# A change to a kernel

A Trainium2 kernel in raw Bass. Each change is traced through the code before it is run; then its result is given, and at the end why.

## The inputs

From the reference program:

~~~python
kernel_name = 'mk_flamingo_gated_d1_seqx_r8_2be15c'
~~~

The reference program's inputs, by name, type and shape:

~~~text
x: float32 [8, 128, 128]
ctx_1024: float32 [8, 128, 128]
g_xattn: float32 [1]
g_ffn: float32 [1]
L0_xattn_Wq: float32 [128, 128]
L0_xattn_bq: float32 [128]
L0_xattn_Wkv: float32 [128, 256]
L0_xattn_bkv: float32 [256]
L0_xattn_Wout: float32 [128, 128]
L0_xattn_bout: float32 [128]
L0_ffn_Wg: float32 [8, 128]
L0_ffn_W1: float32 [8, 512, 128]
L0_ffn_b1: float32 [8, 512]
L0_ffn_Wo: float32 [128, 256]
L0_ffn_bo: float32 [128]
~~~

## The kernel

This version passes the check below.

~~~python
import concourse.bass as bass
from concourse import mybir
from contextlib import ExitStack
def flamingo_gated_block(nc, x, ctx_in, g_xattn, g_ffn, Wq, bq, Wkv, bkv, Wout, bout, Wg, W1, b1, Wo, bo, out):
    fp32, fp32r, u32 = mybir.dt.float32, mybir.dt.float32r, mybir.dt.uint32
    ALU, ACT, AX = mybir.AluOpType, mybir.ActivationFunctionType, mybir.AxisListType
    T, P, D = x.shape
    NH = 16
    HD = D // NH
    NG = 4
    HG = NH // NG
    GP = P // NG
    SCALE = float(HD) ** -0.5
    NE, H2, _ = W1.shape
    NC = H2 // P
    HH = H2 // 2
    PH = HH // NC
    LN_EPS, TOP_EPS = 1e-5, 1e-9
    T0 = 2
    RB = 4
    PAIRS = NE // 2
    es = ExitStack()
    with es:
        def sb(name, shape, dt=fp32):
            return es.enter_context(nc.sbuf_tensor(name, shape, dt))
        def sem(name):
            return es.enter_context(nc.semaphore(name))
        xs = sb("xs", [P, T, D])
        cs = sb("cs", [P, T, D])
        wq = sb("wq", [D, D])
        wkv = sb("wkv", [D, 2 * D])
        wout = sb("wout", [D, D])
        wo = sb("wo", [D, HH])
        wg = sb("wg", [NE, D])
        w1 = sb("w1", [P, NE, NC * D])
        b1s = sb("b1s", [P, NE, NC])
        bqk = sb("bqk", [D, 3])
        bvb = sb("bvb", [P, 2 * D])
        boutb = sb("boutb", [P, D])
        bob = sb("bob", [P, D])
        gates = sb("gates", [P, 2])
        ident = sb("ident", [P, P])
        head_mask = sb("head_mask", [P, HG])
        row_mask = sb("row_mask", [P, HG])
        ones_r = sb("ones_r", [P, NG, P], fp32r)
        group_mask = sb("group_mask", [P, NG])
        idle = sb("idle", [P, 512], mybir.dt.bfloat16)
        half_pow = sb("half_pow", [P, T])
        iota8 = sb("iota8", [P, NE])
        tanh_g = sb("tanh_g", [P, 2])
        wqk = sb("wqk", [D, 2, D])
        wv = sb("wv", [D, D])
        wout_t = sb("wout_t", [D, D])
        wo_t = sb("wo_t", [D, HH])
        woT = sb("woT", [P, 2, D])
        wgT = sb("wgT", [D, NE])
        bob_t = sb("bob_t", [P, D])
        stats = sb("stats", [P, T, 6])
        mv = sb("mv", [P, T, 2])
        var_eps = sb("var_eps", [P, T])
        rstd = sb("rstd", [P, T])
        xn = sb("xn", [P, 3, D])
        xcT = sb("xcT", [D, 2, 2 * P])
        qk = sb("qk", [D, 2, 2, P])
        qk_hi = sb("qk_hi", [D, 3, 2, P], fp32r)
        qk_lo = sb("qk_lo", [D, 3, 2, P], fp32r)
        q_hi_m = sb("q_hi_m", [D, 3, HG, P], fp32r)
        q_lo_m = sb("q_lo_m", [D, 3, HG, P], fp32r)
        k_hi_m = sb("k_hi_m", [D, 2, HG, P], fp32r)
        v_pad = sb("v_pad", [P, 3, NH, GP])
        neg_max = sb("neg_max", [P, 2, P])
        max_m = sb("max_m", [P, 2, HG, P], fp32r)
        probs = sb("probs", [P, 2, NG, HG * P])
        o_sb = sb("o_sb", [P, 2, NG, P])
        rden = sb("rden", [P, NH])
        att = sb("att", [P, 2, D])
        attT = sb("attT", [D, 2, P])
        x1 = sb("x1", [P, T, D])
        stats2 = sb("stats2", [P, 2, 6])
        mv2 = sb("mv2", [P, 2, 2])
        var2 = sb("var2", [P, 2])
        rstd2 = sb("rstd2", [P, 2])
        xn2 = sb("xn2", [P, 2, D])
        xn2T = sb("xn2T", [D, 2, P])
        x_hi = sb("x_hi", [D, T, P], fp32r)
        x_lo = sb("x_lo", [D, T, P], fp32r)
        lg = sb("lg", [P, T, NE])
        lmax = sb("lmax", [P, RB])
        lsub = sb("lsub", [P, RB, NE])
        pe8 = sb("pe8", [P, RB, NE])
        psum8 = sb("psum8", [P, RB])
        prec8 = sb("prec8", [P, RB])
        pr8 = sb("pr8", [P, RB, NE])
        top8 = sb("top8", [P, RB, 8])
        idx8 = sb("idx8", [P, RB, 8], u32)
        idxf = sb("idxf", [P, RB, 2])
        s2 = sb("s2", [P, RB])
        r2 = sb("r2", [P, RB])
        w2 = sb("w2", [P, RB, 2])
        eq8 = sb("eq8", [P, 2, RB, NE])
        comb = sb("comb", [P, T, NE])
        scomb = sb("scomb", [P, T])
        wsum = sb("wsum", [P, NE, NC])
        w_copy = sb("w_copy", [P, D])
        w1b = sb("w1b", [P, NE, NC])
        w_hi = sb("w_hi", [D, NE, H2], fp32r)
        w_lo = sb("w_lo", [D, NE, H2], fp32r)
        sig = sb("sig", [P, 3, 2, HH])
        gl = sb("gl", [P, NE - 1, HH])
        gacc = sb("gacc", [P, 2, HH])
        gsum = sb("gsum", [P, 2, HH])
        gb = sb("gb", [P, HH])
        bo_share = sb("bo_share", [P, RB, D])
        gT = sb("gT", [P, 2, 2, P])
        y = sb("y", [P, 2, D])
        ps = es.enter_context(nc.psum_tensor("ps", [P, 8, 512], fp32))
        MXB, SCB, PVB, AB, WB, OB = 0, 2, 4, 5, 6, 7
        d_x = [sem(f"d_x{n}") for n in range(2)]
        d_c = [sem(f"d_c{n}") for n in range(2)]
        d_w1 = [sem(f"d_w1_{n}") for n in range(4)]
        d_out = [sem(f"d_out{n}") for n in range(2)]
        d_g, d_wq, d_wkv, d_bqk, d_bv, d_bout, d_wout, d_wo, d_wg, d_bo, d_b1 = [
            sem(n) for n in ("d_g", "d_wq", "d_wkv", "d_bqk", "d_bv", "d_bout", "d_wout", "d_wo", "d_wg", "d_bo",
                             "d_b1")]
        (s_setup, s_AT, s_AP, s_MX, s_mT, s_SC, s_PV, s_OT, s_aT, s_OP, s_XT, s_RT, s_WT, s_FF, s_GT, s_WO) = [
            sem(n) for n in ("s_setup", "s_AT", "s_AP", "s_MX", "s_mT", "s_SC", "s_PV", "s_OT", "s_aT", "s_OP",
                             "s_XT", "s_RT", "s_WT", "s_FF", "s_GT", "s_WO")]
        (a_tanh, a_setup, a_xc, a_hi, a_exp, a_o, a_aT, a_xT, a_lg, a_re, a_wh, a_sum, a_sig, a_gT) = [
            sem(n) for n in ("a_tanh", "a_setup", "a_xc", "a_hi", "a_exp", "a_o", "a_aT", "a_xT", "a_lg", "a_re",
                             "a_wh", "a_sum", "a_sig", "a_gT")]
        (v_chain, v_masks, v_idle, v_wqk, v_bout, v_var, v_xres, v_xn, v_qk, v_v, v_lo, v_max, v_mm, v_at, v_x1, v_var2, v_xn2,
         v_x2, v_route, v_comb, v_b1, v_wo, v_wl, v_woT, v_ones, v_g, v_gb, v_gs, v_y) = [
            sem(n) for n in ("v_chain", "v_masks", "v_idle", "v_wqk", "v_bout", "v_var", "v_xres", "v_xn", "v_qk", "v_v", "v_lo",
                             "v_max", "v_mm", "v_at", "v_x1", "v_var2", "v_xn2", "v_x2", "v_route", "v_comb",
                             "v_b1", "v_wo", "v_wl", "v_woT", "v_ones", "v_g", "v_gb", "v_gs", "v_y")]
        (p_zero, p_ident, p_const, p_iota, p_rstd, p_km, p_qh, p_ql, p_rstd2, p_wa, p_acc, p_res, p_x1) = [
            sem(n) for n in ("p_zero", "p_ident", "p_const", "p_iota", "p_rstd", "p_km", "p_qh", "p_ql", "p_rstd2", "p_wa",
                             "p_acc", "p_res", "p_x1")]
        block = es.enter_context(nc.Block())
        def bc(ap, n):
            return ap.unsqueeze(2).to_broadcast([ap.shape[0], ap.shape[1], n])
        def rep(ap, n):
            return ap.unsqueeze(1).to_broadcast([ap.shape[0], n, ap.shape[1]])
        def logits_bank(t):
            return OB if t < T - 2 else WB
        def on(t):
            return 0 <= t < T
        BUSY = (9, 1, 3, 2, 1, 3, 5, 4, 3)
        LAST = T * PAIRS - 1
        LAST_ADDED = 3
        EARLY = 7
        ROUTE = {EARLY + 1: (2, 3), EARLY + 2: (4, 5), EARLY + 3: (6,), EARLY + 4: (7,), EARLY + 5: (8,),
                 EARLY + 6: (9, 10), EARLY + 7: (11,)}
        ROUTE_STAGES = 12
        steps = range(-2, T + 2)
        @block.sync
        def _(sp):
            xt = x.rearrange("t p d -> p t d")
            w1t = W1.rearrange("e (p c) d -> p e (c d)", c=NC)
            sp.dma_start(xs[:, 0:T0], xt[:, 0:T0]).then_inc(d_x[0], 16)
            sp.dma_start(wq[:, :], Wq).then_inc(d_wq, 16)
            sp.dma_start(bvb[:, :], bkv.partition_broadcast(P)).then_inc(d_bv, 16)
            sp.dma_start(xs[:, T0:T], xt[:, T0:T]).then_inc(d_x[1], 16)
            sp.dma_start(w1[:, 0:2, :], w1t[:, 0:2, :]).then_inc(d_w1[0], 16)
            sp.dma_start(boutb[:, :], bout.partition_broadcast(P)).then_inc(d_bout, 16)
            sp.dma_start(cs[:, T0:T], ctx_in.rearrange("t p d -> p t d")[:, T0:T]).then_inc(d_c[1], 16)
            sp.dma_start(b1s[:, :, :], b1.rearrange("e (p c) -> p e c", c=NC)).then_inc(d_b1, 16)
            sp.dma_start(wout[:, :], Wout).then_inc(d_wout, 16)
            sp.dma_start(bob[:, :], bo.partition_broadcast(P)).then_inc(d_bo, 16)
            sp.dma_start(wo[:, :], Wo).then_inc(d_wo, 16)
            sp.dma_start(wg[:, :], Wg).then_inc(d_wg, 16)
            for n in range(1, 4):
                sp.dma_start(w1[:, 2 * n:2 * n + 2, :], w1t[:, 2 * n:2 * n + 2, :]).then_inc(d_w1[n], 16)
            for t in range(T):
                sp.wait_ge(v_y, t + 1)
                sp.dma_start(out[t], y[:, t % 2, :]).then_inc(d_out[t % 2], 16)
            for n in range(2):
                sp.wait_ge(d_out[n], 16 * (T // 2))
        @block.gpsimd
        def _(pool):
            nc.gpsimd.memset(ident[:, :], 0.0).then_inc(p_zero, 1)
            pool.dma_start(gates[:, 0:1], g_xattn.partition_broadcast(P)).then_inc(d_g, 16)
            pool.dma_start(gates[:, 1:2], g_ffn.partition_broadcast(P)).then_inc(d_g, 16)
            pool.wait_ge(p_zero, 1)
            nc.gpsimd.affine_select(out=ident[:, :], in_=ident[:, :], compare_op=ALU.not_equal, fill=1.0, base=0,
                                    pattern=[[-1, P]], channel_multiplier=1).then_inc(p_ident, 1)
            nc.gpsimd.memset(half_pow[:, :], -0.5).then_inc(p_const, 1)
            pool.wait_ge(v_var, 1)
            pool.wait_ge(p_const, 1)
            nc.gpsimd.tensor_tensor(rstd[:, 0:T0], var_eps[:, 0:T0], half_pow[:, 0:T0], ALU.pow).then_inc(p_rstd, 1)
            nc.gpsimd.memset(v_pad[:, 0], 0.0).then_inc(p_const, 1)
            nc.gpsimd.memset(v_pad[:, 1:3], 0.0).then_inc(p_const, 1)
            nc.gpsimd.memset(neg_max[:, :, :], 0.0).then_inc(p_const, 1)
            pool.wait_ge(p_const, 4)
            nc.gpsimd.memset(v_pad[:, :, :, HD:HD + 1], 1.0).then_inc(p_const, 1)
            for e in range(NE):
                nc.gpsimd.memset(iota8[:, e:e + 1], float(e)).then_inc(p_iota, 1)
            def biased_w1(e):
                pool.wait_ge(v_b1, e + 1)
                w = w1[:, e, :].rearrange("p (c d) -> p c d", c=NC)
                nc.gpsimd.tensor_tensor(w, w, bc(w1b[:, e, :], D), ALU.add).then_inc(p_wa, 1)
            def masked(t):
                hm = bc(head_mask[:, :], P)
                if t == 0:
                    pool.wait_ge(v_masks, 1)
                pool.wait_ge(a_hi, t + 1)
                if t >= 2:
                    pool.wait_ge(s_MX, NG * (t - 1))
                nc.gpsimd.tensor_tensor(k_hi_m[:, t % 2], rep(qk_hi[:, t % 3, 1, :].bitcast(fp32), HG), hm,
                                        ALU.mult).then_inc(p_km, 1)
                if t >= 3:
                    pool.wait_ge(s_SC, NG * (t - 2))
                nc.gpsimd.tensor_tensor(q_hi_m[:, t % 3], rep(qk_hi[:, t % 3, 0, :].bitcast(fp32), HG), hm,
                                        ALU.mult).then_inc(p_qh, 1)
                pool.wait_ge(v_lo, t + 1)
                nc.gpsimd.tensor_tensor(q_lo_m[:, t % 3], rep(qk_lo[:, t % 3, 0, :].bitcast(fp32), HG), hm,
                                        ALU.mult).then_inc(p_ql, 1)
                if t == 0:
                    pool.wait_ge(v_var, 2)
                    nc.gpsimd.tensor_tensor(rstd[:, T0:T], var_eps[:, T0:T], half_pow[:, T0:T],
                                            ALU.pow).then_inc(p_rstd, 1)
            def expert_added(t, e):
                pool.wait_ge(v_g, NE * t + e + 1)
                if e > 1:
                    pool.wait_ge(p_acc, (NE - 3) * t + e - 1)
                nc.gpsimd.tensor_tensor(gacc[:, t % 2, :], gacc[:, t % 2, :], gl[:, e - 1, :],
                                        ALU.add).then_inc(p_acc, 1)
            def bias_residual(b):
                t = RB * b
                pool.wait_ge(v_route, ROUTE_STAGES * (b + 1))
                if b:
                    pool.wait_ge(p_res, 2 * b)
                nc.gpsimd.tensor_tensor(bo_share[:, :, :], rep(bob_t[:, :], RB), bc(scomb[:, t:t + RB], D),
                                        ALU.mult).then_inc(p_res, 1)
                pool.wait_ge(p_res, 2 * b + 1)
                nc.gpsimd.tensor_tensor(x1[:, t:t + RB, :], x1[:, t:t + RB, :], bo_share[:, :, :],
                                        ALU.add).then_inc(p_res, 1)
            for i in steps:
                if on(i + 2):
                    masked(i + 2)
                if on(i + 1):
                    biased_w1(i + 1)
                if i == -1:
                    pool.wait_ge(v_bout, 1)
                    nc.gpsimd.tensor_tensor(x1[:, :, :], xs[:, :, :], rep(boutb[:, :], T), ALU.add).then_inc(p_x1, 1)
                if i == T:
                    bias_residual(0)
                if i == T:
                    for e in range(1, 4):
                        expert_added(0, e)
                if on(i - 1):
                    t = i - 1
                    pool.wait_ge(v_var2, t + 1)
                    nc.gpsimd.tensor_tensor(rstd2[:, t % 2:t % 2 + 1], var2[:, t % 2:t % 2 + 1],
                                            half_pow[:, 0:1], ALU.pow).then_inc(p_rstd2, 1)
            for t in range(T):
                if t == RB:
                    bias_residual(1)
                for e in range(4 if t == 0 else 1, NE - 2 if t < T - 1 else LAST_ADDED + 1):
                    expert_added(t, e)
        @block.scalar
        def _(act):
            ct = ctx_in.rearrange("t p d -> p t d")
            act.dma_start(cs[:, 0:T0], ct[:, 0:T0]).then_inc(d_c[0], 16)
            act.dma_start(wkv[:, :], Wkv).then_inc(d_wkv, 16)
            act.dma_start(bqk[:, 0:1], bq.unsqueeze(1)).then_inc(d_bqk, 16)
            act.dma_start(bqk[:, 1:3], bkv.rearrange("(d two) -> d two", two=2)).then_inc(d_bqk, 16)
            act.wait_ge(d_g, 32)
            nc.scalar.activation(tanh_g[:, :], gates[:, :], ACT.Tanh).then_inc(a_tanh, 1)
            def row_sum(e, c):
                if c == 0:
                    act.wait_ge(d_w1[e // 2], 16)
                if e >= 1 or c >= 1:
                    act.wait_ge(a_sum, NC * e + c)
                nc.scalar.activation(w_copy[:, :], w1[:, e, D * c:D * (c + 1)], ACT.Copy,
                                     accum_out=wsum[:, e, c:c + 1]).then_inc(a_sum, 1)
            def exp(t, g):
                act.wait_ge(s_SC, NG * t + g + 1)
                if t >= 2:
                    act.wait_ge(s_PV, NG * (t - 2) + g + 1)
                nc.scalar.activation(probs[:, t % 2, g, :], ps[:, SCB + g % 2, :], ACT.Exp).then_inc(a_exp, 1)
            def logits_out(t):
                act.wait_ge(s_RT, t + 1)
                nc.scalar.copy(lg[:, t, :], ps[:, logits_bank(t), 0:NE]).then_inc(a_lg, 1)
            def router_exp(b):
                act.wait_ge(v_route, ROUTE_STAGES * b + 2)
                nc.scalar.activation(pe8[:, :, :], lsub[:, :, :], ACT.Sigmoid if b else ACT.Exp).then_inc(a_re, 1)
            def sigmoid(n):
                if n >= 3:
                    act.wait_ge(v_g, 2 * (n - 2))
                for k, e in enumerate(((0, 2),) if n < LAST else ((0, 1), (1, 2))):
                    act.wait_ge(s_FF, n + 1 + k)
                    b = 2 * (n % 3)
                    nc.scalar.activation(
                        sig[:, n % 3, e[0]:e[1], :].rearrange("p e (c h) -> p e c h", c=NC),
                        ps[:, b + e[0]:b + e[1], :].rearrange("p e (c h) -> p e c h", c=NC)[:, :, :, PH:P],
                        ACT.Sigmoid).then_inc(a_sig, 1)
            def hidden_out(t):
                act.wait_ge(s_GT, t + 1)
                if t >= 2:
                    act.wait_ge(s_WO, t - 1)
                nc.scalar.copy(gT[:, t % 2, :, :], ps[:, 6, 0:2 * P]).then_inc(a_gT, 1)
            for i in steps:
                if on(i + 2):
                    t = i + 2
                    act.wait_ge(s_AT, t + 1)
                    if t >= 2:
                        act.wait_ge(s_AP, t - 1)
                    nc.scalar.copy(xcT[:, t % 2, :], ps[:, AB, 0:2 * P]).then_inc(a_xc, 1)
                if on(i - 1):
                    t = i - 1
                    act.wait_ge(s_PV, NG * (t + 1))
                    if t >= 2:
                        act.wait_ge(s_OT, t - 1)
                    nc.scalar.copy(o_sb[:, t % 2, :, :], ps[:, PVB, :]).then_inc(a_o, 1)
                if 3 <= i < T + 1:
                    logits_out(i - 3)
                if i == T:
                    sigmoid(0)
                if on(i):
                    exp(i, 0)
                    exp(i, 1)
                if i > -2 and on(i + 2):
                    row_sum(i + 2, 0)
                if on(i + 2):
                    t = i + 2
                    act.wait_ge(v_qk, t + 1)
                    if t >= 3:
                        act.wait_ge(s_SC, NG * (t - 2))
                        act.wait_ge(p_ql, t - 2)
                    nc.scalar.copy(qk_hi[:, t % 3, :, :], qk[:, t % 2, :, :]).then_inc(a_hi, 1)
                if i > -2 and on(i + 2):
                    row_sum(i + 2, 1)
                if on(i):
                    act.wait_ge(s_WT, i + 1)
                    nc.scalar.copy(w_hi[:, i, :], ps[:, WB, :]).then_inc(a_wh, 1)
                if i == T:
                    sigmoid(1)
                    sigmoid(2)
                if on(i - 1):
                    t = i - 1
                    act.wait_ge(s_aT, t + 1)
                    if t >= 2:
                        act.wait_ge(s_OP, t - 1)
                    nc.scalar.copy(attT[:, t % 2, :], ps[:, OB, 0:P]).then_inc(a_aT, 1)
                if on(i):
                    exp(i, 2)
                if i > -2 and on(i + 2):
                    row_sum(i + 2, 2)
                if i > -2 and on(i + 2):
                    row_sum(i + 2, 3)
                if on(i):
                    exp(i, 3)
                if i == T - 2:
                    router_exp(0)
                if i == -2:
                    for c in range(NC):
                        row_sum(0, c)
                if i == T:
                    sigmoid(3)
                    sigmoid(4)
                if on(i - 2):
                    t = i - 2
                    act.wait_ge(s_XT, t + 1)
                    if t >= 2:
                        act.wait_ge(s_RT, t - 1)
                        act.wait_ge(v_x2, t - 1)
                    nc.scalar.copy(xn2T[:, t % 2, :], ps[:, OB, 0:P]).then_inc(a_xT, 1)
                if i == T:
                    sigmoid(5)
                if i == T + 1:
                    logits_out(T - 2)
                    sigmoid(6)
                    logits_out(T - 1)
                    hidden_out(0)
            for n in range(EARLY, T * PAIRS):
                sigmoid(n)
                if n % PAIRS == 2:
                    hidden_out(n // PAIRS - 1)
                if n == EARLY:
                    router_exp(1)
            hidden_out(T - 1)
        @block.vector
        def _(dve):
            chain = [0]
            def link(ins):
                chain[0] += 1
                ins.then_inc(v_chain, 1)
                dve.wait_ge(v_chain, chain[0])
            def statistics(n, tiles):
                dve.wait_ge(d_x[n], 16)
                for t in tiles:
                    last = nc.vector.bn_stats(stats[:, t, :], xs[:, t, :])
                link(last)
                for t in tiles:
                    last = nc.vector.bn_aggr(mv[:, t, :], stats[:, t, :])
                link(last)
                nc.vector.tensor_scalar(var_eps[:, tiles[0]:tiles[-1] + 1], mv[:, tiles[0]:tiles[-1] + 1, 1],
                                        LN_EPS, None, ALU.add).then_inc(v_var, 1)
            nc.vector.memset(idle[:, :], 0.0).then_inc(v_idle, 1)
            statistics(0, range(0, T0))
            dve.wait_ge(p_ident, 1)
            nc.vector.tensor_reduce(head_mask[:, :], ident[:, :].rearrange("p (g r d) -> p r g d", g=NG, r=HG),
                                    AX.XY, ALU.add)
            nc.vector.tensor_reduce(row_mask[:, :], ident[:, :].rearrange("p (g c) -> p c g", g=NG)[:, 0:HG, :],
                                    AX.X, ALU.add).then_inc(v_masks, 1)
            link(nc.vector.tensor_reduce(group_mask[:, :], ident[:, :].rearrange("p (g c) -> p g c", g=NG),
                                         AX.X, ALU.add))
            nc.vector.tensor_copy(ones_r[:, :, :], bc(group_mask[:, :], P)).then_inc(v_ones, 1)
            def bias_shares(e):
                dve.wait_ge(a_sum, NC * (e + 1))
                if e == 0:
                    dve.wait_ge(d_b1, 16)
                link(nc.vector.tensor_tensor(w1b[:, e, :], b1s[:, e, :], wsum[:, e, :], ALU.subtract))
                nc.vector.tensor_scalar(w1b[:, e, :], w1b[:, e, :], 1.0 / D, None, ALU.mult).then_inc(v_b1, 1)
            def normalized(t):
                if t in (0, T0):
                    dve.wait_ge(p_rstd, 1 + (t == T0))
                if t >= 3:
                    dve.wait_ge(s_AT, t - 2)
                nc.vector.tensor_scalar(xn[:, t % 3, :], xs[:, t, :], mv[:, t, 0:1], rstd[:, t:t + 1],
                                        ALU.subtract, ALU.mult).then_inc(v_xn, 1)
            def maxima(t, g):
                dve.wait_ge(s_MX, NG * t + g + 1)
                if g == 0 and t >= 2:
                    dve.wait_ge(s_mT, t - 1)
                if g == 0 and t == 0:
                    dve.wait_ge(p_const, 4)
                nc.vector.tensor_reduce(neg_max[:, t % 2, GP * g:GP * g + HG],
                                        ps[:, MXB + g % 2, :].rearrange("p (r j) -> p r j", r=HG),
                                        AX.X, ALU.max, negate=True).then_inc(v_max, 1)
            def route(b, stages):
                t0 = RB * b
                L = lg[:, t0:t0 + RB, :]
                for k in stages:
                    if k > 0:
                        dve.wait_ge(v_route, ROUTE_STAGES * b + k)
                    if k == 0:
                        dve.wait_ge(a_lg, t0 + RB)
                        last = nc.vector.tensor_reduce(lmax[:, :], L, AX.X, ALU.max)
                    elif k == 1:
                        last = nc.vector.tensor_tensor(lsub[:, :, :], L, bc(lmax[:, :], NE), ALU.subtract)
                    elif k == 2:
                        dve.wait_ge(a_re, b + 1)
                        if b:
                            link(nc.vector.tensor_scalar(lsub[:, :, :], pe8[:, :, :], -1.0, 1.0, ALU.mult, ALU.add))
                            link(nc.vector.reciprocal(lsub[:, :, :], lsub[:, :, :]))
                            link(nc.vector.tensor_tensor(pe8[:, :, :], pe8[:, :, :], lsub[:, :, :], ALU.mult))
                        last = nc.vector.tensor_reduce(psum8[:, :], pe8[:, :, :], AX.X, ALU.add)
                    elif k == 3:
                        last = nc.vector.reciprocal(prec8[:, :], psum8[:, :])
                    elif k == 4:
                        last = nc.vector.tensor_tensor(pr8[:, :, :], pe8[:, :, :], bc(prec8[:, :], NE), ALU.mult)
                    elif k == 5:
                        for n in range(RB):
                            last = nc.vector.max(top8[:, n, :], pr8[:, n, :])
                    elif k == 6:
                        for n in range(RB):
                            nc.vector.max_index(idx8[:, n, :], top8[:, n, :], pr8[:, n, :])
                        last = nc.vector.tensor_tensor(s2[:, :], top8[:, :, 0], top8[:, :, 1], ALU.add)
                    elif k == 7:
                        nc.vector.tensor_copy(idxf[:, :, :], idx8[:, :, 0:2])
                        last = nc.vector.tensor_scalar(s2[:, :], s2[:, :], TOP_EPS, None, ALU.add)
                    elif k == 8:
                        if b == 0:
                            dve.wait_ge(p_iota, NE)
                        for n in range(2):
                            nc.vector.tensor_tensor(eq8[:, n, :, :], rep(iota8[:, :], RB), bc(idxf[:, :, n], NE),
                                                    ALU.is_equal)
                        last = nc.vector.reciprocal(r2[:, :], s2[:, :])
                    elif k == 9:
                        last = nc.vector.tensor_tensor(w2[:, :, :], top8[:, :, 0:2], bc(r2[:, :], 2), ALU.mult)
                    elif k == 10:
                        nc.vector.tensor_tensor(scomb[:, t0:t0 + RB], w2[:, :, 0], w2[:, :, 1], ALU.add)
                        for n in range(2):
                            last = nc.vector.tensor_tensor(eq8[:, n, :, :], eq8[:, n, :, :], bc(w2[:, :, n], NE),
                                                           ALU.mult)
                    else:
                        last = nc.vector.tensor_tensor(comb[:, t0:t0 + RB, :], eq8[:, 0, :, :], eq8[:, 1, :, :],
                                                       ALU.add)
                    last.then_inc(v_route, 1)
            def gated(n):
                t = n // PAIRS
                if n in (0, RB * PAIRS):
                    dve.wait_ge(v_route, ROUTE_STAGES * (n // (RB * PAIRS) + 1))
                for e in (2 * (n % PAIRS), 2 * (n % PAIRS) + 1):
                    if n < LAST or e < NE - 1:
                        dve.wait_ge(a_sig, n + 1)
                    else:
                        dve.wait_ge(a_sig, n + 2)
                    if e == 0:
                        dst = gacc[:, t % 2, :]
                        if t >= 2:
                            dve.wait_ge(v_gs, t - 1)
                    else:
                        dst = gl[:, e - 1, :]
                        if t >= 1 and e < NE - 2:
                            dve.wait_ge(p_acc, (NE - 3) * (t - 1) + e)
                    h4 = ps[:, 2 * (n % 3) + e % 2, :].rearrange("p (c h) -> p c h", c=NC)
                    nc.vector.scalar_tensor_tensor(
                        dst.rearrange("p (c h) -> p c h", c=NC), h4[:, :, 0:PH], comb[:, t, e:e + 1],
                        sig[:, n % 3, e % 2, :].rearrange("p (c h) -> p c h", c=NC),
                        ALU.mult, ALU.mult).then_inc(v_g, 1)
                    if n == LAST and e == NE - 2:
                        dve.wait_ge(p_acc, (NE - 3) * t + LAST_ADDED)
                        dve.wait_ge(v_gb, T)
                        nc.vector.tensor_tensor(gb[:, :], gb[:, :], gacc[:, t % 2, :], ALU.add).then_inc(v_gb, 1)
                if n == LAST - 1 or (n < LAST and n % PAIRS == PAIRS - 1):
                    dve.wait_ge(v_g, 2 * (n + 1))
                    nc.vector.tensor_tensor(gb[:, :], gl[:, e - 2, :], gl[:, e - 1, :], ALU.add).then_inc(v_gb, 1)
            def experts_sum(t):
                if t >= 2:
                    dve.wait_ge(s_GT, t - 1)
                if t < T - 1:
                    dve.wait_ge(v_gb, t + 1)
                    dve.wait_ge(p_acc, (NE - 3) * (t + 1))
                    nc.vector.tensor_tensor(gsum[:, t % 2, :], gb[:, :], gacc[:, t % 2, :], ALU.add).then_inc(v_gs, 1)
                else:
                    dve.wait_ge(v_gb, T + 1)
                    link(nc.vector.tensor_tensor(gb[:, :], gb[:, :], gl[:, NE - 3, :], ALU.add))
                    dve.wait_ge(v_g, NE * T)
                    nc.vector.tensor_tensor(gsum[:, t % 2, :], gb[:, :], gl[:, NE - 2, :], ALU.add).then_inc(v_gs, 1)
            def result(t):
                if t % RB == 0:
                    dve.wait_ge(p_res, 2 * (t // RB + 1))
                dve.wait_ge(s_WO, t + 1)
                if t >= 2:
                    dve.wait_ge(d_out[t % 2], 16 * (t // 2))
                nc.vector.tensor_tensor(y[:, t % 2, :], ps[:, 7, 0:D], x1[:, t, :], ALU.add).then_inc(v_y, 1)
            normalized(0)
            normalized(1)
            dve.wait_ge(d_wq, 16)
            nc.vector.tensor_scalar(wqk[:, 0, :], wq[:, :], SCALE, None, ALU.mult)
            dve.wait_ge(d_wkv, 16)
            kv = wkv[:, :].rearrange("p (d two) -> p two d", two=2)
            nc.vector.tensor_copy(wqk[:, 1, :], kv[:, 0, :])
            nc.vector.tensor_copy(wv[:, :], kv[:, 1, :]).then_inc(v_wqk, 1)
            dve.wait_ge(d_bqk, 32)
            link(nc.vector.tensor_scalar(bqk[:, 0:1], bqk[:, 0:1], SCALE, None, ALU.mult))
            for i in steps:
                if i == 1:
                    dve.wait_ge(s_setup, 1)
                    nc.vector.tensor_copy(woT[:, :, :], ps[:, OB, 0:2 * P].rearrange("p (k d) -> p k d", k=2))
                    nc.vector.tensor_copy(wgT[:, :], ps[:, OB, 2 * P:2 * P + NE]).then_inc(v_woT, 1)
                if on(i + 1):
                    maxima(i + 1, 0)
                    maxima(i + 1, 1)
                if on(i - 1):
                    t = i - 1
                    dve.wait_ge(s_OT, t + 1)
                    o = ps[:, OB, :].rearrange("p (h c) -> p h c", c=GP)
                    if t >= 2:
                        dve.wait_ge(s_aT, t - 1)
                    link(nc.vector.reciprocal(rden[:, :], o[:, :, HD]))
                    nc.vector.tensor_tensor(att[:, t % 2, :].rearrange("p (h c) -> p h c", c=HD), o[:, :, 0:HD],
                                            bc(rden[:, :], HD), ALU.mult).then_inc(v_at, 1)
                if i == T - 2:
                    route(0, range(0, 2))
                if i == T - 1:
                    route(0, range(2, 8))
                if i == T:
                    gated(0)
                    gated(1)
                    gated(2)
                if on(i + 2):
                    t = i + 2
                    dve.wait_ge(s_AP, t + 1)
                    nc.vector.tensor_tensor(qk[:, t % 2, :, :], ps[:, AB, 0:2 * P].rearrange("p (k d) -> p k d", k=2),
                                            bc(bqk[:, 0:2], P), ALU.add).then_inc(v_qk, 1)
                    if t == 0:
                        dve.wait_ge(d_bv, 16)
                        dve.wait_ge(p_const, 5)
                    if t >= 3:
                        dve.wait_ge(s_PV, NG * (t - 2))
                    nc.vector.tensor_tensor(v_pad[:, t % 3, :, 0:HD],
                                            ps[:, AB, 2 * P:3 * P].rearrange("p (h c) -> p h c", c=HD),
                                            bvb[:, :].rearrange("p (h c two) -> p h c two", c=HD, two=2)[:, :, :, 1],
                                            ALU.add).then_inc(v_v, 1)
                if on(i + 1):
                    maxima(i + 1, 2)
                if i == 0:
                    dve.wait_ge(d_wout, 16)
                    nc.vector.tensor_scalar(wout_t[:, :], wout[:, :], tanh_g[:, 0:1], None, ALU.mult)
                    dve.wait_ge(d_bo, 16)
                    nc.vector.tensor_scalar(bob_t[:, :], bob[:, :], tanh_g[:, 1:2], None, ALU.mult).then_inc(v_xres, 1)
                    dve.wait_ge(d_wo, 16)
                    nc.vector.tensor_scalar(wo_t[:, :].rearrange("d (c p) -> d c p", c=NC),
                                            wo[:, :].rearrange("d (p c) -> d c p", c=NC),
                                            tanh_g[:, 1:2], None, ALU.mult).then_inc(v_wo, 1)
                if on(i + 2):
                    t = i + 2
                    dve.wait_ge(a_hi, t + 1)
                    if t >= 3:
                        dve.wait_ge(s_SC, NG * (t - 2))
                        dve.wait_ge(p_ql, t - 2)
                    nc.vector.tensor_tensor(qk_lo[:, t % 3, :, :], qk[:, t % 2, :, :],
                                            qk_hi[:, t % 3, :, :].bitcast(fp32), ALU.subtract).then_inc(v_lo, 1)
                if on(i):
                    dve.wait_ge(a_wh, i + 1)
                    nc.vector.tensor_tensor(w_lo[:, i, :], ps[:, WB, :], w_hi[:, i, :].bitcast(fp32),
                                            ALU.subtract).then_inc(v_wl, 1)
                if i == -2:
                    statistics(1, range(T0, T))
                if on(i + 1):
                    bias_shares(i + 1)
                if on(i + 1):
                    maxima(i + 1, 3)
                if on(i - 1):
                    t = i - 1
                    dve.wait_ge(s_OP, t + 1)
                    if t == 0:
                        dve.wait_ge(p_x1, 1)
                    ins = nc.vector.tensor_tensor(x1[:, t, :], ps[:, OB, 0:D], x1[:, t, :], ALU.add)
                    ins.then_inc(v_x1, 1)
                    dve.wait_ge(v_x1, t + 1)
                    link(nc.vector.bn_stats(stats2[:, t % 2, :], x1[:, t, :]))
                    link(nc.vector.bn_aggr(mv2[:, t % 2, :], stats2[:, t % 2, :]))
                    nc.vector.tensor_scalar(var2[:, t % 2:t % 2 + 1], mv2[:, t % 2, 1:2], LN_EPS, None,
                                            ALU.add).then_inc(v_var2, 1)
                if i == T - 1:
                    route(0, range(8, ROUTE_STAGES))
                if on(i + 1):
                    t = i + 1
                    dve.wait_ge(s_mT, t + 1)
                    if t >= 2:
                        dve.wait_ge(s_SC, NG * (t - 1))
                    nc.vector.tensor_tensor(max_m[:, t % 2, :, :], rep(ps[:, WB, 0:P], HG), bc(row_mask[:, :], P),
                                            ALU.mult).then_inc(v_mm, 1)
                if i == -1:
                    normalized(2)
                    dve.wait_ge(a_tanh, 1)
                    dve.wait_ge(d_bout, 16)
                    nc.vector.tensor_scalar(boutb[:, :], boutb[:, :], tanh_g[:, 0:1], None,
                                            ALU.mult).then_inc(v_bout, 1)
                if on(i + 4) and i > -2:
                    normalized(i + 4)
                if i == T:
                    gated(3)
                if on(i - 1):
                    t = i - 1
                    dve.wait_ge(p_rstd2, t + 1)
                    if t >= 2:
                        dve.wait_ge(s_XT, t - 1)
                    nc.vector.tensor_scalar(xn2[:, t % 2, :], x1[:, t, :], mv2[:, t % 2, 0:1],
                                            rstd2[:, t % 2:t % 2 + 1], ALU.subtract, ALU.mult).then_inc(v_xn2, 1)
                if on(i - 2):
                    t = i - 2
                    dve.wait_ge(a_xT, t + 1)
                    link(nc.vector.tensor_scalar(x_hi[:, t, :], xn2T[:, t % 2, :], 1.0, None, ALU.add))
                    nc.vector.scalar_tensor_tensor(x_lo[:, t, :], xn2T[:, t % 2, :], 1.0,
                                                   x_hi[:, t, :].bitcast(fp32), ALU.add,
                                                   ALU.subtract).then_inc(v_x2, 1)
                if i == T:
                    gated(4)
                    experts_sum(0)
                    gated(5)
                if i == T + 1:
                    gated(6)
                    route(1, range(0, 2))
            for n in range(EARLY, T * PAIRS):
                gated(n)
                if n in ROUTE:
                    route(1, ROUTE[n])
                if n % PAIRS == 0:
                    experts_sum(n // PAIRS - 1)
                if n % PAIRS == PAIRS - 1 and n < LAST:
                    result(n // PAIRS - 1)
            experts_sum(T - 1)
            result(T - 2)
            result(T - 1)
        @block.tensor
        def _(pe):
            mm = nc.tensor.matmul
            def max_scores(t, g):
                n = NG * t + g
                if g == 0:
                    pe.wait_ge(p_km, t + 1)
                    if t == 0:
                        pe.wait_ge(v_ones, 1)
                if n >= 2:
                    pe.wait_ge(v_max, n - 1)
                r = slice(GP * g, GP * (g + 1))
                mm(ps[:, MXB + g % 2, :], qk_hi[r, t % 3, 0, :], k_hi_m[r, t % 2, :, :], start=True,
                   stop=True).then_inc(s_MX, 1)
            def scores(t, g):
                n = NG * t + g
                if n >= 2:
                    pe.wait_ge(a_exp, n - 1)
                if g == 0:
                    pe.wait_ge(p_ql, t + 1)
                r = slice(GP * g, GP * (g + 1))
                o = ps[:, SCB + g % 2, :]
                mm(o, qk_hi[r, t % 3, 1, :], q_hi_m[r, t % 3, :, :], start=True, stop=False)
                mm(o, qk_hi[r, t % 3, 1, :], q_lo_m[r, t % 3, :, :], start=False, stop=False)
                mm(o, qk_lo[r, t % 3, 1, :], q_hi_m[r, t % 3, :, :], start=False, stop=False)
                if g == 0:
                    pe.wait_ge(v_mm, t + 1)
                mm(o, ones_r[:, g, :], max_m[:, t % 2, :, :], start=False, stop=True).then_inc(s_SC, 1)
            def weighted(t, g):
                pe.wait_ge(a_exp, NG * t + g + 1)
                if g == 0 and t >= 1:
                    pe.wait_ge(a_o, t)
                for r in range(HG):
                    last = mm(ps[GP * r:GP * (r + 1), PVB, P * g:P * (g + 1)], v_pad[:, t % 3, HG * g + r, :],
                              probs[:, t % 2, g, P * r:P * (r + 1)], start=True, stop=True)
                last.then_inc(s_PV, 1)
            def logits(t):
                pe.wait_ge(a_xT, t + 1)
                if t >= 1:
                    pe.wait_ge(a_lg, t)
                mm(ps[:, logits_bank(t), 0:NE], xn2T[:, t % 2, :], wgT[:, :], start=True, stop=True).then_inc(s_RT, 1)
            def experts(n):
                t, j = n // PAIRS, n % PAIRS
                if j == 0:
                    pe.wait_ge(v_x2, t + 1)
                if n == 0:
                    pe.wait_ge(v_max, NG * T)
                if n == 1:
                    pe.wait_ge(a_exp, NG * T)
                if n == 2:
                    pe.wait_ge(a_o, T)
                if n >= 3:
                    pe.wait_ge(v_g, 2 * (n - 2))
                if t == 0:
                    pe.wait_ge(v_wl, 2 * j + 2)
                for e in (2 * j, 2 * j + 1):
                    o = ps[:, 2 * (n % 3) + e % 2, :]
                    mm(o, x_hi[:, t, :], w_hi[:, e, :], start=True, stop=False)
                    mm(o, x_hi[:, t, :], w_lo[:, e, :], start=False, stop=False)
                    last = mm(o, x_lo[:, t, :], w_hi[:, e, :], start=False, stop=True)
                    if n == LAST and e % 2 == 0:
                        last.then_inc(s_FF, 1)
                last.then_inc(s_FF, 1)
            def down(t):
                pe.wait_ge(a_gT, t + 1)
                if t >= 1:
                    pe.wait_ge(v_y, t)
                for k in range(2):
                    last = mm(ps[:, 7, 0:D], gT[:, t % 2, k, :], woT[:, k, :], start=(k == 0), stop=(k == 1))
                last.then_inc(s_WO, 1)
            def turn(t):
                pe.wait_ge(v_gs, t + 1)
                if t == 0:
                    pe.wait_ge(a_lg, T)
                else:
                    pe.wait_ge(a_gT, t)
                for k in range(2):
                    last = nc.tensor.transpose(ps[:, 6, P * k:P * (k + 1)], gsum[:, t % 2, P * k:P * (k + 1)],
                                               ident[:, :])
                last.then_inc(s_GT, 1)
            def keep_busy(n):
                for _ in range(n):
                    mm(ps[:, OB, :], idle[:, 0:P], idle[:, :], start=True, stop=True)
            pe.wait_ge(v_idle, 1)
            keep_busy(BUSY[0])
            pe.wait_ge(p_ident, 1)
            for i in steps:
                if on(i + 2):
                    t = i + 2
                    pe.wait_ge(v_xn, t + 1)
                    if t in (0, T0):
                        pe.wait_ge(d_c[t == T0], 16)
                    if t >= 1:
                        pe.wait_ge(v_v, t)
                    nc.tensor.transpose(ps[:, AB, 0:P], xn[:, t % 3, :], ident[:, :])
                    nc.tensor.transpose(ps[:, AB, P:2 * P], cs[:, t, :], ident[:, :]).then_inc(s_AT, 1)
                    if t < 2:
                        keep_busy(BUSY[1 + 2 * t])
                if on(i - 1):
                    weighted(i - 1, 3)
                if 3 <= i < T + 1:
                    logits(i - 3)
                if i == T:
                    experts(1)
                if on(i):
                    scores(i, 0)
                if on(i + 1):
                    max_scores(i + 1, 0)
                    max_scores(i + 1, 1)
                if i == -1:
                    keep_busy(BUSY[5])
                if on(i - 1):
                    t = i - 1
                    pe.wait_ge(a_o, t + 1)
                    if t == 0:
                        pe.wait_ge(v_woT, 1)
                    if t >= 2:
                        pe.wait_ge(a_lg, t - 1)
                    for g in range(NG):
                        last = nc.tensor.transpose(ps[:, OB, P * g:P * (g + 1)], o_sb[:, t % 2, g, :], ident[:, :])
                    last.then_inc(s_OT, 1)
                if i == T:
                    experts(2)
                if on(i):
                    scores(i, 1)
                    weighted(i, 0)
                if on(i + 2):
                    t = i + 2
                    pe.wait_ge(a_xc, t + 1)
                    if t == 0:
                        pe.wait_ge(v_wqk, 1)
                    xT, cT = xcT[:, t % 2, 0:P], xcT[:, t % 2, P:2 * P]
                    mm(ps[:, AB, 0:P], wqk[:, 0, :], xT, start=True, stop=True)
                    mm(ps[:, AB, P:2 * P], wqk[:, 1, :], cT, start=True, stop=True)
                    mm(ps[:, AB, 2 * P:3 * P], cT, wv[:, :], start=True, stop=True).then_inc(s_AP, 1)
                    if t < 2:
                        keep_busy(BUSY[2 + 2 * t])
                if on(i + 1):
                    max_scores(i + 1, 2)
                if on(i):
                    pe.wait_ge(p_wa, i + 1)
                    pe.wait_ge(v_mm, i + 1)
                    for c in range(NC):
                        last = nc.tensor.transpose(ps[:, WB, P * c:P * (c + 1)],
                                                   w1[:, i, D * c:D * (c + 1)], ident[:, :])
                    last.then_inc(s_WT, 1)
                if on(i - 1):
                    t = i - 1
                    pe.wait_ge(v_at, t + 1)
                    nc.tensor.transpose(ps[:, OB, 0:P], att[:, t % 2, :], ident[:, :]).then_inc(s_aT, 1)
                if i == T:
                    experts(3)
                if on(i):
                    scores(i, 2)
                    weighted(i, 1)
                if on(i + 1):
                    max_scores(i + 1, 3)
                if i == -1:
                    keep_busy(BUSY[6])
                if on(i - 1):
                    t = i - 1
                    pe.wait_ge(a_aT, t + 1)
                    if t == 0:
                        pe.wait_ge(v_xres, 1)
                    mm(ps[:, OB, 0:D], attT[:, t % 2, :], wout_t[:, :], start=True, stop=True).then_inc(s_OP, 1)
                if i == -1:
                    keep_busy(BUSY[7])
                if on(i):
                    scores(i, 3)
                    weighted(i, 2)
                if i == T - 1:
                    experts(0)
                if on(i - 2):
                    t = i - 2
                    if i == T:
                        experts(4)
                    if on(i - 1):
                        pe.wait_ge(v_x1, i)
                    if t == T - 1:
                        pe.wait_ge(a_xT, t)
                    elif t >= 1:
                        pe.wait_ge(a_lg, t)
                    pe.wait_ge(v_xn2, t + 1)
                    nc.tensor.transpose(ps[:, OB, 0:P], xn2[:, t % 2, :], ident[:, :]).then_inc(s_XT, 1)
                if on(i + 1):
                    t = i + 1
                    pe.wait_ge(v_max, NG * (t + 1))
                    if t >= 1:
                        pe.wait_ge(v_wl, t)
                    nc.tensor.transpose(ps[:, WB, 0:P], neg_max[:, t % 2, :], ident[:, :]).then_inc(s_mT, 1)
                if i == -1:
                    keep_busy(BUSY[8])
                if i == T:
                    experts(5)
                if i == T + 1:
                    logits(T - 2)
                    experts(6)
                    logits(T - 1)
                if i == T + 1:
                    turn(0)
                if i == 0:
                    pe.wait_ge(v_wo, 1)
                    for k in range(2):
                        nc.tensor.transpose(ps[:, OB, k * D:(k + 1) * D], wo_t[:, k * P:(k + 1) * P], ident[:, :])
                    pe.wait_ge(d_wg, 16)
                    nc.tensor.transpose(ps[:, OB, 2 * P:2 * P + NE], wg[:, :], ident[0:NE, 0:NE]).then_inc(s_setup, 1)
            for n in range(EARLY, T * PAIRS):
                experts(n)
                if n % PAIRS == 2:
                    turn(n // PAIRS - 1)
                if n % PAIRS == 3:
                    down(n // PAIRS - 1)
            turn(T - 1)
            down(T - 1)
_INS = ["x", "ctx_1024", "g_xattn", "g_ffn", "L0_xattn_Wq", "L0_xattn_bq", "L0_xattn_Wkv", "L0_xattn_bkv",
        "L0_xattn_Wout", "L0_xattn_bout", "L0_ffn_Wg", "L0_ffn_W1", "L0_ffn_b1", "L0_ffn_Wo", "L0_ffn_bo"]
def kernel(**inputs):
    import numpy as np
    import concourse.bacc as bacc
    from concourse.bass_utils import run_bass_kernel_spmd
    nc = bacc.Bacc("TRN2", target_bir_lowering=False, num_devices=1)
    arrays, args = {}, []
    for name in _INS:
        a = np.ascontiguousarray(inputs[name])
        arrays[f"in_{name}"] = a
        args.append(nc.dram_tensor(f"in_{name}", a.shape, mybir.dt.from_np(a.dtype), kind="ExternalInput").ap())
    shape = inputs["x"].shape
    out = nc.dram_tensor("out", shape, mybir.dt.float32, kind="ExternalOutput").ap()
    flamingo_gated_block(nc, *args, out)
    r = run_bass_kernel_spmd(nc, [arrays], core_ids=[0])
    return r.results[0]["out"]
~~~

## The check

Each version is built for the chip and then run in the instruction-level simulator with its race detector on. The run must end, and the outputs must be finite and agree with the reference within bounds. A version can fail by a data race, a semaphore race, a deadlock, NaN or inf, wrong values, a read of memory that it has not written, or a refusal by the build. The simulator fills memory that was never written with NaN and refuses most reads of bytes that still belong to an earlier tile.

## Change 1, to the kernel above

~~~diff
--- before.py
+++ after.py
@@ -145,6 +145,7 @@
             return OB if t < T - 2 else WB
         def on(t):
             return 0 <= t < T
+        GROUPS = (0, T0, 2 * T0, T)
         BUSY = (9, 1, 3, 2, 1, 3, 5, 4, 3)
         LAST = T * PAIRS - 1
         LAST_ADDED = 3
@@ -185,9 +186,12 @@
             nc.gpsimd.affine_select(out=ident[:, :], in_=ident[:, :], compare_op=ALU.not_equal, fill=1.0, base=0,
                                     pattern=[[-1, P]], channel_multiplier=1).then_inc(p_ident, 1)
             nc.gpsimd.memset(half_pow[:, :], -0.5).then_inc(p_const, 1)
-            pool.wait_ge(v_var, 1)
+            def inverse_deviation(n):
+                g = slice(GROUPS[n], GROUPS[n + 1])
+                pool.wait_ge(v_var, n + 1)
+                nc.gpsimd.tensor_tensor(rstd[:, g], var_eps[:, g], half_pow[:, g], ALU.pow).then_inc(p_rstd, 1)
             pool.wait_ge(p_const, 1)
-            nc.gpsimd.tensor_tensor(rstd[:, 0:T0], var_eps[:, 0:T0], half_pow[:, 0:T0], ALU.pow).then_inc(p_rstd, 1)
+            inverse_deviation(0)
             nc.gpsimd.memset(v_pad[:, 0], 0.0).then_inc(p_const, 1)
             nc.gpsimd.memset(v_pad[:, 1:3], 0.0).then_inc(p_const, 1)
             nc.gpsimd.memset(neg_max[:, :, :], 0.0).then_inc(p_const, 1)
@@ -216,9 +220,7 @@
                 nc.gpsimd.tensor_tensor(q_lo_m[:, t % 3], rep(qk_lo[:, t % 3, 0, :].bitcast(fp32), HG), hm,
                                         ALU.mult).then_inc(p_ql, 1)
                 if t == 0:
-                    pool.wait_ge(v_var, 2)
-                    nc.gpsimd.tensor_tensor(rstd[:, T0:T], var_eps[:, T0:T], half_pow[:, T0:T],
-                                            ALU.pow).then_inc(p_rstd, 1)
+                    inverse_deviation(1)
             def expert_added(t, e):
                 pool.wait_ge(v_g, NE * t + e + 1)
                 if e > 1:
@@ -243,6 +245,7 @@
                 if i == -1:
                     pool.wait_ge(v_bout, 1)
                     nc.gpsimd.tensor_tensor(x1[:, :, :], xs[:, :, :], rep(boutb[:, :], T), ALU.add).then_inc(p_x1, 1)
+                    inverse_deviation(2)
                 if i == T:
                     bias_residual(0)
                 if i == T:
@@ -320,6 +323,12 @@
                 if on(i):
                     exp(i, 0)
                     exp(i, 1)
+                if i == -1:
+                    for c in range(NC):
+                        row_sum(0, c)
+                if i == T:
+                    sigmoid(3)
+                    sigmoid(4)
                 if i > -2 and on(i + 2):
                     row_sum(i + 2, 0)
                 if on(i + 2):
@@ -353,12 +362,6 @@
                     exp(i, 3)
                 if i == T - 2:
                     router_exp(0)
-                if i == -2:
-                    for c in range(NC):
-                        row_sum(0, c)
-                if i == T:
-                    sigmoid(3)
-                    sigmoid(4)
                 if on(i - 2):
                     t = i - 2
                     act.wait_ge(s_XT, t + 1)
@@ -387,8 +390,9 @@
                 chain[0] += 1
                 ins.then_inc(v_chain, 1)
                 dve.wait_ge(v_chain, chain[0])
-            def statistics(n, tiles):
-                dve.wait_ge(d_x[n], 16)
+            def statistics(n):
+                tiles = range(GROUPS[n], GROUPS[n + 1])
+                dve.wait_ge(d_x[n > 0], 16)
                 for t in tiles:
                     last = nc.vector.bn_stats(stats[:, t, :], xs[:, t, :])
                 link(last)
@@ -398,7 +402,7 @@
                 nc.vector.tensor_scalar(var_eps[:, tiles[0]:tiles[-1] + 1], mv[:, tiles[0]:tiles[-1] + 1, 1],
                                         LN_EPS, None, ALU.add).then_inc(v_var, 1)
             nc.vector.memset(idle[:, :], 0.0).then_inc(v_idle, 1)
-            statistics(0, range(0, T0))
+            statistics(0)
             dve.wait_ge(p_ident, 1)
             nc.vector.tensor_reduce(head_mask[:, :], ident[:, :].rearrange("p (g r d) -> p r g d", g=NG, r=HG),
                                     AX.XY, ALU.add)
@@ -414,8 +418,8 @@
                 link(nc.vector.tensor_tensor(w1b[:, e, :], b1s[:, e, :], wsum[:, e, :], ALU.subtract))
                 nc.vector.tensor_scalar(w1b[:, e, :], w1b[:, e, :], 1.0 / D, None, ALU.mult).then_inc(v_b1, 1)
             def normalized(t):
-                if t in (0, T0):
-                    dve.wait_ge(p_rstd, 1 + (t == T0))
+                if t in GROUPS:
+                    dve.wait_ge(p_rstd, 1 + GROUPS.index(t))
                 if t >= 3:
                     dve.wait_ge(s_AT, t - 2)
                 nc.vector.tensor_scalar(xn[:, t % 3, :], xs[:, t, :], mv[:, t, 0:1], rstd[:, t:t + 1],
@@ -600,11 +604,11 @@
                     nc.vector.tensor_tensor(w_lo[:, i, :], ps[:, WB, :], w_hi[:, i, :].bitcast(fp32),
                                             ALU.subtract).then_inc(v_wl, 1)
                 if i == -2:
-                    statistics(1, range(T0, T))
+                    statistics(1)
+                if on(i + 1):
+                    maxima(i + 1, 3)
                 if on(i + 1):
                     bias_shares(i + 1)
-                if on(i + 1):
-                    maxima(i + 1, 3)
                 if on(i - 1):
                     t = i - 1
                     dve.wait_ge(s_OP, t + 1)
@@ -628,11 +632,13 @@
                                             ALU.mult).then_inc(v_mm, 1)
                 if i == -1:
                     normalized(2)
+                    normalized(3)
                     dve.wait_ge(a_tanh, 1)
                     dve.wait_ge(d_bout, 16)
                     nc.vector.tensor_scalar(boutb[:, :], boutb[:, :], tanh_g[:, 0:1], None,
                                             ALU.mult).then_inc(v_bout, 1)
-                if on(i + 4) and i > -2:
+                    statistics(2)
+                if on(i + 4) and i >= 0:
                     normalized(i + 4)
                 if i == T:
                     gated(3)
~~~

### Trace

1. The diff, in its order:
 - `GROUPS = (0, T0, 2 * T0, T)` is added. With T = 8 (the two route batches use RB = 4) it is (0, 2, 4, 8).
 - Pool: `inverse_deviation(n)` replaces two `rstd` powers. Group 2 comes after the `x1` sum at i = -1. It touches `v_var`, `p_rstd`, `rstd`, `var_eps`.
 - Scalar: the four `row_sum(0, c)` move from the end of i = -2 to i = -1, after the exp pair. In the same hunk `sigmoid(3)` and `sigmoid(4)` at i = T move up to that place. These touch `a_sum`, `a_sig`, `s_FF`, `sig` and PSUM banks 0 to 3.
 - Vector: `statistics(n)` takes its tiles from `GROUPS`, and `normalized` tests `t in GROUPS`.
 - Vector: `maxima(i + 1, 3)` goes before `bias_shares(i + 1)`.
 - Vector: at i = -1 `normalized(3)` and `statistics(2)` are explicit, and the generic call starts at i >= 0.

2. Are the groups complete and ordered? Statistics 0, 1, 2 write `mv` and `var_eps` columns 0:2, 2:4, 4:8 and raise `v_var` to 1, 2, 3. Pool waits for 1, 2, 3 in turn, after `p_const` reached 1 for `half_pow`. `normalized(0)` waits `p_rstd` 1, `normalized(2)` waits 2 and `normalized(4)` waits 3. `normalized(8)` never occurs, because `on(i + 4)` bounds it. `statistics(2)` waits `d_x[True]`, that is `d_x[1]`, which covers xs[:, 2:8]. Every column has a writer before its reader.

3. Can the new Pool wait for `v_var` 3 block? Pool first performs the `x1` sum after `v_bout` 1. Vector raises `v_bout` and then runs `statistics(2)`, which needs only its load and its own chain. Before that, `normalized(2)` needs `p_rstd` 2, raised at the end of `masked(0)`, and `normalized(3)` needs `s_AT` 1, long raised. The x tiles t = 3 to 7 are each normalized once: 3 at i = -1, then 4 to 7 at i = 0 to 3. That closes.

4. Does the delayed `row_sum(0, c)` starve anyone? `bias_shares(0)` on Vector is at i = -1 and needs `a_sum` 4. Scalar reaches those sums at i = -1 after copying `xcT` for t = 1, which needs `s_AT` 2. That comes from the PE after `v_v` 1, raised by Vector at i = -2. The sums run 0, 1, 2, 3, then `row_sum(1, 0)` waits `a_sum` 4, matching `NC * e + c`. Scalar then proceeds to `a_hi` 2, which Pool's `masked(1)` needs. No cycle appears.

5. Does swapping `maxima` and `bias_shares` form a cycle? `maxima(1, 3)` at i = 0 needs `s_MX` 8. The PE gets there after `scores(0, 2)`, and before it waits `p_wa` 1, which follows `v_b1` 1 from Vector at i = -1. The swapped share at i = 0 yields `v_b1` 2, first needed at i = 1. For i = 6 the same shift holds. Closed.

6. What is Scalar's order at i = T = 8 now? It is: `o_sb` copy for t = 7, `logits_out(5)`, `sigmoid(0)`, then `sigmoid(3)`, `sigmoid(4)`, then `sigmoid(1)`, `sigmoid(2)`, then the `attT` copy. The old order had 3 and 4 after 1, 2 and the `attT` copy. `a_sig` is a plain count and `gated(n)` reads it as "sigmoid n is finished" through `dve.wait_ge(a_sig, n + 1)`.

7. Can `sigmoid(3)` run at all? It waits `v_g` >= 2 and `s_FF` >= 4. Vector at i = 8 writes `att` for t = 7, then `gated(0)` with `a_sig` 1, giving `v_g` 2. The PE at i = 8 does `experts(1)`, the o transposes, `experts(2)`, the `att` transpose after `v_at` 8, and `experts(3)` after `v_g` 2. `experts(0)` was at i = 7, so `s_FF` becomes 4. Both waits are met. `sigmoid(3)` writes sig[:, 0] from banks 0 and 1 and raises `a_sig` to 2.

8. Who reads on that 2? `gated(1)` waits `a_sig` >= 2 and now passes. Its operand is `sig[:, n % 3, e % 2, :]` with n = 1, slot 1. Slot 1 is written by `sigmoid(4)` and, behind it in the changed order, by `sigmoid(1)`, and neither has run. `sigmoid(4)` also waits `v_g` >= 4, which only `gated(1)` can raise, so `gated(1)` is certain to read first. The bytes of sig[:, 1] hold the simulator's NaN fill. The products for e = 2 and e = 3 go to gl[:, 1] and gl[:, 2] as NaN, because `ALU.mult` keeps NaN. This is so on every schedule.

9. What follows? `v_g` reaches 4. `sigmoid(4)` then waits `s_FF` >= 5. The PE after `experts(3)` reaches `pe.wait_ge(a_aT, t + 1)` with t = 7, needing `a_aT` 8. `experts(4)` lies behind that wait. Scalar's `attT` copy for t = 7 lies behind `sigmoid(4)`. Scalar waits for the PE and the PE for Scalar: a cycle. Vector stalls too, since `gated(2)` needs `a_sig` 3.

10. Would a race be met first? `sigmoid(1)`'s write of slot 1 would be unordered against `gated(1)`'s read, but it is never issued because of step 9. Banks 2 and 3 were finished by `experts(1)`, which `s_FF` 4 covers. In `sigmoid(3)`, banks 0 and 1 are guarded by `v_g` 2 and `s_FF` 4. No race precedes the NaN.

11. Weighing: the group split, sums and swap close. The moved sigmoids break the meaning of `a_sig`. Two certain faults follow: first a product with never-written `sig` slot 1, giving NaN in `gl`, and after it a hang between Scalar and the PE. The NaN comes earlier in execution, and a check of values on the way should meet it first; the hang is the outcome if only final outputs were examined. The forecast is NaN on the way, with the hang as the nearest alternative.

Verdict before the run: it produces NaN or inf (chance of passing: 2 in 100).

### Result

The version read memory that it had not written, or went out of bounds.

~~~text
RuntimeError: Attempt to read data for sbuf tensor sig (id: 86) accessed memory that's uninitialized
~~~

## Trying a fix

Step 8 found this fault: the uninitialized `sig` bytes in the message are slot 1, admitted by `a_sig` 2. Restoring `sigmoid(3)` and `sigmoid(4)` to their place after `router_exp(0)` restores the count's meaning and also removes step 9's wait cycle, while the other moves stay.

~~~diff
--- before.py
+++ after.py
@@ -327,7 +327,4 @@
                     for c in range(NC):
                         row_sum(0, c)
-                if i == T:
-                    sigmoid(3)
-                    sigmoid(4)
                 if i > -2 and on(i + 2):
                     row_sum(i + 2, 0)
@@ -363,4 +360,7 @@
                 if i == T - 2:
                     router_exp(0)
+                if i == T:
+                    sigmoid(3)
+                    sigmoid(4)
                 if on(i - 2):
                     t = i - 2
~~~

Scalar again issues `sigmoid` 0 to 6 in index order, so `a_sig` n + 1 covers every slot read by `gated(n)`. The `attT` copy precedes `sigmoid(4)`, so the PE can reach `experts(4)`. No semaphore total or buffer changes. The remaining risk is a fault hidden in the split statistics, delayed `row_sum(0, c)` or swapped `maxima`; their waits close when recounted, so a pass is strongly expected. Chance of passing: 95 in 100.

The patched version passed the check.

The pass confirms that the restored order cures the fault, with the groups, sums and swap kept; the hunks were not tested singly, and the patched version was not run on a chip. Only the early place of the two sigmoids is given up. In the forecast, "`a_sig` n + 1 covers every slot read by `gated(n)`" is false for `n == LAST`: there `e == NE - 1` waits for `a_sig` n + 2.

## Why change 1 failed

The deciding rule is in the code: `a_sig` only counts, and `dve.wait_ge(a_sig, n + 1)` stands for `sigmoid(n)` only while Scalar issues the sigmoids in rising order. Before the change that program order protected each slot.

A chip would be harmed (not run): nothing in the code stops `gated(1)` from reading leftover bytes, and a hang between Scalar and the PE follows. The patched version has neither fault.

The trace in hindsight. The real cause was reached, but the outcome was named as NaN, whereas the run stopped at the read itself. Step 8 decided it, with step 7 showing that both waits of `sigmoid(3)` are met.

Step 5 is false in "before it waits `p_wa` 1": at i = 0 the PE waits for `p_wa` 1 ahead of `scores(0, 2)` and `max_scores(1, 3)`. No cycle follows, because `v_b1` 1 is raised by Vector at i = -1. It is also false in "first needed at i = 1": Pool's `biased_w1(1)` waits for `v_b1` 2 at i = 0.

Step 11 is false in "a check of values on the way should meet it first": the check refused the uninitialized read. For the same reason step 8 is false for the run in saying that the products go to `gl` as NaN: no product was formed.

Step 10 is false in saying that `sigmoid(1)`'s write of slot 1 would be unordered against `gated(1)`'s read. In the changed order `sigmoid(1)` stands behind `sigmoid(4)`, whose wait for `v_g` 4 is met only after both reads of `gated(1)`. Its conclusion that no race comes first still holds.

The patched version keeps the groups, sums and swap, so those doubts are settled for the check. The hang in step 9 was not reached in the run.

To carry over. When calls that raise one counting semaphore are reordered on an engine, check for each waiter that the count it awaits still implies the particular buffer slot it reads, and that no moved wait now stands ahead of the work that satisfies it.
